# Slot one-hot moved from the vector engine to the scalar engine in the edge-sort pipeline, with the rank scan split and node, deviation and place steps rescheduled

A Trainium2 kernel in raw Bass, reviewed for correctness before it was run.

## The reference

~~~python
import numpy as np
import jax
import jax.numpy as jnp
def _softmax(x, axis=-1):
    return jax.nn.softmax(x, axis=axis)
def _gelu(x):
    return jax.nn.gelu(x, approximate=True)
def _silu(x):
    return jax.nn.silu(x)
def _sigmoid(x):
    return jax.nn.sigmoid(x)
def _layernorm(x, axis=-1, eps=1e-05):
    m = jnp.mean(x, axis=axis, keepdims=True)
    v = jnp.var(x, axis=axis, keepdims=True)
    return (x - m) / jnp.sqrt(v + eps)
def _scatter_add(tgt, idx, src, axis=0):
    return tgt.at[idx].add(src)
def _segment_sum(src, seg, n):
    return jax.ops.segment_sum(src, seg, n)
kernel_name = 'mk_gnn_resnorm_d2_gnn_r8_ce1a88'
def setup_inputs(seed: int=0):
    np.random.seed(seed)
    _w = jnp.asarray
    def _rec_inputs():
        import jax
        import jax.numpy as jnp
        _gk = jax.random.key(seed)
        x = -0.0003713 + 1 * jax.random.normal(jax.random.fold_in(_gk, 1), (6250, 256), jnp.float32)
        _s = jax.random.randint(jax.random.fold_in(_gk, 2), (100000,), 0, 6250, jnp.int32)
        _d = jax.random.randint(jax.random.fold_in(_gk, 3), (100000,), 0, 6250, jnp.int32)
        _loop = jnp.arange(6250, dtype=jnp.int32)
        src = jnp.concatenate([_s, _d, _loop])
        dst = jnp.concatenate([_d, _s, _loop])
        _o = jnp.argsort(dst, stable=True)
        src = src[_o]
        dst = dst[_o]
        edge_attr_128 = -0.000128692 + 0.999872 * jax.random.normal(jax.random.fold_in(_gk, 12), (206250, 128), jnp.float32)
        edge_attr_64 = -5.3897e-05 + 0.999841 * jax.random.normal(jax.random.fold_in(_gk, 13), (206250, 64), jnp.float32)
        return (x, src, dst, edge_attr_128, edge_attr_64)
    x, src, dst, edge_attr_128, edge_attr_64 = _rec_inputs()
    def _L0_gnn_setup():
        import jax, jax.numpy as jnp
        import numpy as np
        N_NODES = 6250
        N_EDGES = 50000
        D_NODE = 256
        D_EDGE = 64
        LN_EPS = 1e-06
        def _layer_norm(x, scale, bias):
            mu = jnp.mean(x, axis=-1, keepdims=True)
            var = jnp.mean(jnp.square(x - mu), axis=-1, keepdims=True)
            return (x - mu) * jax.lax.rsqrt(var + LN_EPS) * scale + bias
        def _glorot(key, shape):
            fan_in, fan_out = shape
            std = jnp.sqrt(2.0 / (fan_in + fan_out))
            return std * jax.random.normal(key, shape, dtype=jnp.float32)
        def _relu_mlp_skip(x, Ws, bs):
            n = len(Ws)
            for i, (W, b) in enumerate(zip(Ws, bs)):
                y = x @ W + b
                if i < n - 1:
                    y = jax.nn.relu(y)
                x = x + y if y.shape[-1] == x.shape[-1] else y
            return x
        key = jax.random.key(seed)
        ks = jax.random.split(key, 10)
        inp = {'nodes': jax.random.normal(ks[0], (N_NODES, D_NODE), dtype=jnp.float32), 'edges': jax.random.normal(ks[1], (N_EDGES, D_EDGE), dtype=jnp.float32), 'senders': jax.random.randint(ks[2], (N_EDGES,), 0, N_NODES, dtype=jnp.int32), 'receivers': jax.random.randint(ks[3], (N_EDGES,), 0, N_NODES, dtype=jnp.int32), 'W_message': _glorot(ks[4], (D_NODE + D_EDGE, D_NODE)), 'mlp_W0': _glorot(ks[5], (D_NODE, D_NODE)), 'mlp_b0': jnp.zeros((D_NODE,), jnp.float32), 'mlp_W1': _glorot(ks[6], (D_NODE, D_NODE)), 'mlp_b1': jnp.zeros((D_NODE,), jnp.float32), 'mlp_W2': _glorot(ks[7], (D_NODE, D_NODE)), 'mlp_b2': jnp.zeros((D_NODE,), jnp.float32), 'ln_aggr_scale': jnp.ones((D_NODE,), jnp.float32), 'ln_aggr_bias': jnp.zeros((D_NODE,), jnp.float32), 'ln_out_scale': jnp.ones((D_NODE,), jnp.float32), 'ln_out_bias': jnp.zeros((D_NODE,), jnp.float32)}
        return inp
    _L0_gnn_all = _L0_gnn_setup()
    _L0_gnn_in = {k: v for k, v in _L0_gnn_all.items() if k in ('W_message', 'mlp_W0', 'mlp_b0', 'mlp_W1', 'mlp_b1', 'mlp_W2', 'mlp_b2', 'ln_aggr_scale', 'ln_aggr_bias', 'ln_out_scale', 'ln_out_bias')}
    del _L0_gnn_all
    def _L1_gnn_setup():
        import jax, jax.numpy as jnp
        import numpy as np
        SLOPE = 0.2
        N_NODES = 1250
        N_EDGES = 40000
        D_NODE = 256
        D_EDGE = 128
        D_HID = 256
        key = jax.random.key(seed)
        ks = jax.random.split(key, 10)
        node_features = jax.random.normal(ks[0], (N_NODES, D_NODE), dtype=jnp.float32)
        edge_features = jax.random.normal(ks[1], (N_EDGES, D_EDGE), dtype=jnp.float32)
        edge_index = jax.random.randint(ks[2], (2, N_EDGES), 0, N_NODES, dtype=jnp.int64)
        def lin(k, fan_in, fan_out):
            lim = 1.0 / np.sqrt(fan_in)
            kw, kb = jax.random.split(k)
            W = jax.random.uniform(kw, (fan_in, fan_out), minval=-lim, maxval=lim, dtype=jnp.float32)
            b = jax.random.uniform(kb, (fan_out,), minval=-lim, maxval=lim, dtype=jnp.float32)
            return (W, b)
        w_W, w_b = lin(ks[3], D_NODE, D_HID)
        ew_W, ew_b = lin(ks[4], D_EDGE, D_HID)
        a_W, a_b = lin(ks[5], 3 * D_HID, 1)
        return {'node_features': node_features, 'edge_features': edge_features, 'edge_index': edge_index, 'w_W': w_W, 'w_b': w_b, 'ew_W': ew_W, 'ew_b': ew_b, 'a_W': a_W, 'a_b': a_b}
    _L1_gnn_all = _L1_gnn_setup()
    _L1_gnn_in = {k: v for k, v in _L1_gnn_all.items() if k in ('w_W', 'w_b', 'ew_W', 'ew_b', 'a_W', 'a_b')}
    del _L1_gnn_all
    return {'x': x, 'src': src, 'dst': dst, 'edge_attr_128': edge_attr_128, 'edge_attr_64': edge_attr_64, 'L0_gnn_W_message': _L0_gnn_in['W_message'], 'L0_gnn_mlp_W0': _L0_gnn_in['mlp_W0'], 'L0_gnn_mlp_b0': _L0_gnn_in['mlp_b0'], 'L0_gnn_mlp_W1': _L0_gnn_in['mlp_W1'], 'L0_gnn_mlp_b1': _L0_gnn_in['mlp_b1'], 'L0_gnn_mlp_W2': _L0_gnn_in['mlp_W2'], 'L0_gnn_mlp_b2': _L0_gnn_in['mlp_b2'], 'L0_gnn_ln_aggr_scale': _L0_gnn_in['ln_aggr_scale'], 'L0_gnn_ln_aggr_bias': _L0_gnn_in['ln_aggr_bias'], 'L0_gnn_ln_out_scale': _L0_gnn_in['ln_out_scale'], 'L0_gnn_ln_out_bias': _L0_gnn_in['ln_out_bias'], 'L1_gnn_w_W': _L1_gnn_in['w_W'], 'L1_gnn_w_b': _L1_gnn_in['w_b'], 'L1_gnn_ew_W': _L1_gnn_in['ew_W'], 'L1_gnn_ew_b': _L1_gnn_in['ew_b'], 'L1_gnn_a_W': _L1_gnn_in['a_W'], 'L1_gnn_a_b': _L1_gnn_in['a_b']}
def reference(x, src, dst, edge_attr_128, edge_attr_64, L0_gnn_W_message, L0_gnn_mlp_W0, L0_gnn_mlp_b0, L0_gnn_mlp_W1, L0_gnn_mlp_b1, L0_gnn_mlp_W2, L0_gnn_mlp_b2, L0_gnn_ln_aggr_scale, L0_gnn_ln_aggr_bias, L0_gnn_ln_out_scale, L0_gnn_ln_out_bias, L1_gnn_w_W, L1_gnn_w_b, L1_gnn_ew_W, L1_gnn_ew_b, L1_gnn_a_W, L1_gnn_a_b):
    import jax
    import jax.numpy as jnp
    def _L0_gnn_ref(nodes, edges, senders, receivers, W_message, mlp_W0, mlp_b0, mlp_W1, mlp_b1, mlp_W2, mlp_b2, ln_aggr_scale, ln_aggr_bias, ln_out_scale, ln_out_bias):
        import jax, jax.numpy as jnp
        import numpy as np
        N_NODES = 6250
        N_EDGES = 50000
        D_NODE = 256
        D_EDGE = 64
        LN_EPS = 1e-06
        def _layer_norm(x, scale, bias):
            mu = jnp.mean(x, axis=-1, keepdims=True)
            var = jnp.mean(jnp.square(x - mu), axis=-1, keepdims=True)
            return (x - mu) * jax.lax.rsqrt(var + LN_EPS) * scale + bias
        def _glorot(key, shape):
            fan_in, fan_out = shape
            std = jnp.sqrt(2.0 / (fan_in + fan_out))
            return std * jax.random.normal(key, shape, dtype=jnp.float32)
        def _relu_mlp_skip(x, Ws, bs):
            n = len(Ws)
            for i, (W, b) in enumerate(zip(Ws, bs)):
                y = x @ W + b
                if i < n - 1:
                    y = jax.nn.relu(y)
                x = x + y if y.shape[-1] == x.shape[-1] else y
            return x
        total_nodes = nodes.shape[0]
        sender_features = nodes[senders]
        msg_in = jnp.concatenate([sender_features, edges], axis=-1)
        messages = msg_in @ W_message
        agg = jax.ops.segment_sum(messages, receivers, num_segments=total_nodes)
        h = _layer_norm(jax.nn.relu(agg) + nodes, ln_aggr_scale, ln_aggr_bias)
        nodes_out = _relu_mlp_skip(h, [mlp_W0, mlp_W1, mlp_W2], [mlp_b0, mlp_b1, mlp_b2])
        nodes_new = _layer_norm(nodes + nodes_out, ln_out_scale, ln_out_bias)
        return nodes_new
    def _L1_gnn_ref(node_features, edge_features, edge_index, w_W, w_b, ew_W, ew_b, a_W, a_b):
        import jax, jax.numpy as jnp
        import numpy as np
        SLOPE = 0.2
        N_NODES = 1250
        N_EDGES = 40000
        D_NODE = 256
        D_EDGE = 128
        D_HID = 256
        N = node_features.shape[0]
        lrelu = lambda x: jax.nn.leaky_relu(x, negative_slope=SLOPE)
        h = lrelu(node_features @ w_W + w_b)
        edge_h = lrelu(edge_features @ ew_W + ew_b)
        tgt = edge_index[0]
        nbr = edge_index[1]
        h_i = h[tgt]
        h_j = h[nbr]
        e_ij = jnp.concatenate([h_i, h_j, edge_h], axis=-1) @ a_W + a_b
        seg_max = jax.ops.segment_max(e_ij, tgt, num_segments=N)
        ex = jnp.exp(e_ij - seg_max[tgt])
        seg_sum = jax.ops.segment_sum(ex, tgt, num_segments=N)
        alpha = ex / seg_sum[tgt]
        msg = alpha * h_j
        out = jax.ops.segment_sum(msg, tgt, num_segments=N)
        return lrelu(out)
    edge_index = jnp.stack([src, dst])
    x = _layernorm(x + _L0_gnn_ref(x, edge_attr_64, src, dst, L0_gnn_W_message, L0_gnn_mlp_W0, L0_gnn_mlp_b0, L0_gnn_mlp_W1, L0_gnn_mlp_b1, L0_gnn_mlp_W2, L0_gnn_mlp_b2, L0_gnn_ln_aggr_scale, L0_gnn_ln_aggr_bias, L0_gnn_ln_out_scale, L0_gnn_ln_out_bias), axis=-1)
    x = _layernorm(x + _L1_gnn_ref(x, edge_attr_128, edge_index, L1_gnn_w_W, L1_gnn_w_b, L1_gnn_ew_W, L1_gnn_ew_b, L1_gnn_a_W, L1_gnn_a_b), axis=-1)
    return x
_drawn_inputs = setup_inputs
def setup_inputs(seed=0):
    import zlib
    import numpy as np
    out = dict(_drawn_inputs(seed))
    spreads = {'L0_gnn_mlp_b0': (0.0, 0.276),
     'L0_gnn_mlp_b1': (0.0, 0.342),
     'L0_gnn_mlp_b2': (0.0, 0.336),
     'L0_gnn_ln_aggr_scale': (1.0, 0.2),
     'L0_gnn_ln_aggr_bias': (0.0, 0.1),
     'L0_gnn_ln_out_scale': (1.0, 0.2),
     'L0_gnn_ln_out_bias': (0.0, 0.1)}
    factors = {'edge_attr_128': 6.929, 'L1_gnn_ew_W': 7.481, 'L1_gnn_ew_b': 37.354, 'L1_gnn_a_W': 5.187}
    for name, (base, spread) in spreads.items():
        noise = np.random.default_rng([zlib.crc32(name.encode()), seed]).standard_normal(out[name].shape)
        drawn = base * np.exp(spread * noise) if base else spread * noise
        out[name] = jnp.asarray(drawn.astype(out[name].dtype))
    for name, factor in factors.items():
        out[name] = (out[name] * factor).astype(out[name].dtype)
    return out
~~~

## The kernel before

This version passed the check below.

Parts that the change does not touch are left out, as marked.

~~~python
from contextlib import ExitStack
import concourse.bass as bass
from concourse import mybir
ALU = mybir.AluOpType
ACT = mybir.ActivationFunctionType
F32 = mybir.dt.float32
BF16 = mybir.dt.bfloat16
I32 = mybir.dt.int32
U32 = mybir.dt.uint32
U16 = mybir.dt.uint16
AX = mybir.AxisListType
P = 128
GC = 4
TURN = 4
L = 16
U = 2
TILES = L * U
EB = 4
SUMS = (5, 5, 5, 4, 4, 4, 4, 4)
HR = 4
SA = sum(SUMS)
NB_SUMS = len(SUMS)
SLOPE = 0.2
LN_EPS = 1e-6
RES_EPS = 1e-5
MASKED = -1e38
LOWEST = -1e37
# ... lines 28 to 36 left out
def build(nc, a, n_nodes, n_edges):
    z = sizes(n_nodes, n_edges)
    NT, NB, GP, RT, EP, NPM, NCH = (z[n] for n in ("tiles", "blocks", "gp", "rec_tiles", "passes", "most_passes", "chunks"))
    USED, NTA = z["used"], z["sum_tiles"]
    NH = NB + 1
    D = a["x"].shape[1]
    DE0 = a["edge64"].shape[2]
    W0 = D + DE0
    KC = D // P
    HW = D + 2
    NS = NT // L
    NGC = RT // GC
    RC = -(-(RT + P) // P)
    SPAN = RC * P * P
    DUMP = RT * P
    FAR = 4096.0
    DST = 1 << (NB * P - 1).bit_length()
    NBP = NB + NB % 2
    N2 = 2 * NBP
    assert N2 <= P
    nodetab = nc.dram_tensor("nodetab", [NH * P, HW], F32, kind="Internal").ap()
    x1_rows = nc.dram_tensor("x1_rows", [NH * P, D], F32, kind="Internal").ap()
    recs = nc.dram_tensor("recs", [2 * SPAN, 1], F32, kind="Internal").ap()
    with ExitStack() as top:
        def sb(name, shape, dt=F32, ctx=top):
            return ctx.enter_context(nc.sbuf_tensor(name, shape, dt))
        def sem(name, ctx=top):
            return ctx.enter_context(nc.semaphore(name))
# ... lines 65 to 70 left out
        def stage_sem(name):
            return nc.alloc_semaphore(name=name)
        banks = [top.enter_context(nc.psum_tensor(f"bank{i}", [P, 512], F32)) for i in range(8)]
        opened = sem("opened")
        def wait_alone(eng, *waits):
            waits = [(on, eng.to_reg(count)) for on, count in waits]
            eng.wait_ge(opened, 1)
            for on, count in waits:
                eng.wait_ge(on, count)
        def in_pairs(t):
            return t.rearrange("p t (c w) -> p t c w", w=2)
        def pairs_over(row, many):
            pairs = row.rearrange("p (c w) -> p c w", w=2)
            return pairs.unsqueeze(1).to_broadcast([P, many, row.shape[1] // 2, 2])
        def over_pairs(two, wide):
            return two.unsqueeze(2).to_broadcast([P, two.shape[1], wide // 2, 2])
        iota = sb("iota", [P, P])
# ... lines 88 to 95 left out
        dump = sb("dump", [P, 1])
        q_start = sb("q_start", [P, NS], I32)
        q_end = sb("q_end", [P, NS], I32)
        redo = sb("redo", [P, 1], I32)
        passes = sb("passes", [P, 1], I32)
        below_bf = sb("below_bf", [P, P], BF16)
        ident_bf = sb("ident_bf", [P, P], BF16)
        ones_bf = sb("ones_bf", [P, P], BF16)
        iota_one = sb("iota_one", [P, P])
        one_up = sb("one_up", [P, P], BF16)
        iota_b = sb("iota_b", [P, NBP], BF16)
        p_all = sb("p_all", [P, NH])
        mid = top.enter_context(ExitStack())
        hi_f = sb("hi_f", [P, NT], BF16, mid)
        key = sb("key", [P, 3, NT], BF16, mid)
        r_all = sb("r_all", [P, NT + TILES], F32, mid)
        early = top.enter_context(ExitStack())
        dst_f = sb("dst_f", [P, NTA], F32, early)
        src_i = sb("src_i", [P, NTA], I32, early)
# ... lines 115 to 117 left out
        with ExitStack() as ctx:
# ... lines 119 to 185 left out
            PACK = 512 // NB
            PIECES = [(n, c, min(512, NPM - c)) for n in range(2) for c in range(0, NPM, 512)]
# ... lines 188 to 233 left out
            def _(dve):
# ... lines 235 to 251 left out
                link(v.tensor_copy(gnum_c[:], gnum_ci[:]))
                link(v.tensor_copy(iota_h[:], iota_i[:, 0:NH]))
                link(v.tensor_scalar(steps[:], iota_i[:, 0:NCH], float(SA), None, ALU.mult))
                link(v.tensor_scalar(ident[:], iota[:], lane[:, 0:1], None, ALU.is_equal))
                link(v.tensor_scalar(below_bf[:], iota[:], lane[:, 0:1], None, ALU.is_gt))
                link(v.memset(iota_b[:], -1.0))
                link(v.tensor_copy(iota_b[:, 0:NB], iota_i[:, 0:NB]))
                link(v.tensor_copy(ident_bf[:], ident[:]))
                link(v.tensor_scalar(iota_one[:], iota[:], 1.0, None, ALU.add))
                link(v.tensor_copy(one_up[:], iota_one[:]))
                link(v.tensor_tensor(pick[:], ident[:, 0:NB], ident[:, NBP:NBP + NB], ALU.add))
                link(v.tensor_scalar(upper_half[:], lane[:], float(NBP), float(SPAN), ALU.is_ge, ALU.mult))
                link(v.tensor_scalar(dump[:], lane[:], float(P), float(DUMP), ALU.mult, ALU.add))
                link(v.tensor_tensor(dump[:], dump[:], upper_half[:], ALU.add))
                dve.wait_ge(idx_in, 4 * 16)
                link(v.tensor_reduce(gmin[:], dst_g[:], AX.X, ALU.min))
                link(v.tensor_reduce(gmax[:], dst_g[:], AX.X, ALU.max))
                for g in (gmin, gmax):
                    link(v.tensor_copy(blk_i[:], g[:]))
                    link(v.tensor_scalar(blk_i[:], blk_i[:], 7, None, ALU.logical_shift_right))
                    link(v.tensor_copy(g[:], blk_i[:]))
                def over_blocks(t):
                    return t.unsqueeze(1).to_broadcast([P, NB, GP])
                d_all = iota_h[:, 0:NB].unsqueeze(2).to_broadcast([P, NB, GP])
                link(v.tensor_tensor(le[:], over_blocks(gmin[:]), d_all, ALU.is_le))
                link(v.tensor_tensor(ge[:], over_blocks(gmax[:]), d_all, ALU.is_ge))
# ... lines 278 to 334 left out
                for g in range(NS):
                    if g >= 2:
                        dve.wait_ge(counted, g - 1)
                    v.tensor_tensor(in_pairs(here[g % 2][:]), pairs_over(iota_b[:], L),
                                    over_pairs(hi_two[:, g * L:(g + 1) * L, :], NBP), ALU.is_equal).then_inc(here_ready, 1)
                dve.wait_ge(kept, -(-NS // PACK))
                shift = (GC * P).bit_length() - 1
# ... lines 342 to 384 left out
        with ExitStack() as ctx:
# ... lines 386 to 396 left out
            hot = [sb(f"hot{u}", [P, max(SUMS), P], F32, ctx) for u in range(HR)]
            picked = [sb(f"picked{j}", [P, max(SUMS)], I32, ctx) for j in range(NB_SUMS)]
            rel = sb("rel", [P, SA], F32, ctx)
            base_cur = sb("base_cur", [P, 1], F32, ctx)
            go = sb("go", [P, 1], F32, ctx)
            feats = sb("feats", [P, 2 * EB * P], F32, ctx)
            unused = sb("unused", [P, EB, D + 2], BF16, ctx)
            a_relu = sb("a_relu", [P, D + 2], F32, ctx)
            r_cur = sb("r_cur", [P, TILES], F32, ctx)
            hf = sb("hf", [P, NB * U, L + 1], BF16, ctx)
            keep = sb("keep", [P, NB * U, L + 1], BF16, ctx)
            upto = sb("upto", [P, NB * U, L + 1], BF16, ctx)
            iota_bt = sb("iota_bt", [P, NB, TILES], BF16, ctx)
            fold = sb("fold", [P, NB * U, L // 2], BF16, ctx)
            hb = sb("hb", [P, TILES, NBP], BF16, ctx)
            rank = sb("rank", [P, TILES], BF16, ctx)
            rank_two = sb("rank_two", [P, TILES, 2], BF16, ctx)
            key_two = sb("key_two", [P, 3, TILES, 2], BF16, ctx)
            r_two = sb("r_two", [P, 3, TILES, 2], BF16, ctx)
            slot = sb("slot", [P, TILES, P], BF16, ctx)
            tagged = sb("tagged", [P, TILES, 3, 2, NBP], BF16, ctx)
            sorted_bf = sb("sorted_bf", [P, 3, N2], BF16, ctx)
            r_rest = sb("r_rest", [P, TILES], F32, ctx)
            out_rows = [sb(f"out_rows{u}", [P, P], F32, ctx) for u in range(U)]
            at_now = [sb(f"at_now{u}", [P, 1], I32, ctx) for u in range(U)]
            x_blk = sb("x_blk", [P, D], F32, ctx)
# ... lines 423 to 443 left out
            o = {n: sem(n, ctx) for n in (
                "y_ready", "logit_ready", "hf_ready", "hb_ready", "tri_ready", "tri_kept", "scanned", "masked", "ranked",
                "slot_ready", "tagged_ready", "sorted", "rows_ready", "at_ready", "summed", "hot_ready",
                "picked_ready", "tot_ready", "base_ready", "rel_ready", "go_ready", "keys_ready", "folded", "packed", "turned", "parts_ready")}
            rows_out = sem("rows_out", ctx)
            nx = {n: sem("n_" + n, ctx) for n in (
                "x", "s", "sps", "st", "agg", "h0", "h0ps", "h0t", "y0", "y1", "y2", "act0", "act1", "act2",
                "res0", "res1", "res2", "back", "x1", "x1ps", "x1t", "hid", "tab", "tab_out", "x1_out", "dve", "p", "var", "std")}
            block = ctx.enter_context(nc.Block())
            TR, TRI = banks[6][:, 0:(KC + 1) * P], banks[6][:, (KC + 1) * P:(KC + 1) * P + NB * U]
            ND, YT = banks[7][:, 0:D], banks[7][:, D:2 * D]
            SORT, TURNED, S_PS = banks[4][:, 0:3 * N2], banks[4][0:N2, 3 * N2:3 * N2 + P], banks[5][:, 0:W0]
            assert 3 * N2 + P <= 512
            Y0, LOG0, SUM0 = 2 * EB, EB, NB_SUMS
            STARTS = [sum(SUMS[:j]) for j in range(NB_SUMS)]
            BATCH = [j for j, n in enumerate(SUMS) for _ in range(n)]
            FIRST, LAST = 3, 30
            SUM_AT = [FIRST + s * (LAST - FIRST + 1) // SA for s in range(SA)]
            def count_of(eng):
                return eng.value_load(passes[0:1, 0:1], min_val=EP, max_val=NPM - 1)
            def block_at(eng, p):
                return eng.value_load(block_i[:, bass.ds(p, 1)], min_val=0, max_val=NB)
            def tile_at(eng, p):
# ... lines 467 to 470 left out
            def _(sp):
# ... lines 472 to 492 left out
                with sp.Fori(0, n) as p:
# ... lines 494 to 496 left out
                    for c in range(TILES // EB):
                        sp.wait_ge(o["y_ready"], p * TILES + (c * EB - EB + Y0))
                        sp.dma_start(feats[:, c % 2 * EB * P:(c % 2 + 1) * EB * P],
                                     a["edge128"][:, bass.ds(e * (TILES * P) + c * EB * P, EB * P)]).then_inc(f_in[c % 2], 16)
                        j, at = c, STARTS[c]
                        sp.wait_ge(o["summed"], p * NB_SUMS + (j + 1))
                        sp.dma_start(rows[:, at:at + SUMS[j], D:W0], a["edge64"][:, bass.ds(t0 + at, SUMS[j]), :]).then_inc(e_in[j], 16)
                load_x(n)
                wait_alone(sp, (nx["tab_out"], n * 16 + 16))
            W_LOADS = 1 + 3 + 6 + 1 + KC * 5 + 1 + 3
            @block.gpsimd
            def _(pool):
# ... lines 509 to 513 left out
                def gathers(p, *batches):
                    for j in batches:
                        wait_alone(pool, (o["picked_ready"], p * NB_SUMS + (j + 1)), (o["summed"], p * NB_SUMS + (j + 1)))
                        for s in range(SUMS[j]):
                            pool.indirect_dma_start(
# ... lines 519 to 535 left out
            def _(pe):
# ... lines 537 to 539 left out
                def edge(p, kk):
                    c = kk // EB
                    if kk % EB == 0:
                        pe.wait_ge(f_in[c % 2], p * (TILES // EB // 2 * 16) + (c // 2 + 1) * 16)
                    if kk % 2 == 0:
                        pe.wait_ge(o["logit_ready"], p * TILES + (kk - EB + 2 + LOG0))
                    y = banks[kk % EB][:, 0:D + 2]
                    f0 = kk % (2 * EB)
                    mm(y, feats[:, f0 * P:(f0 + 1) * P], w_edge[:], start=True, stop=False)
                    mm(y, ones_bf[:], b_parts[:], start=False, stop=True).then_inc(o["y_ready"], 1)
                def add_rows(p, kk):
                    for s in range(SA):
# ... lines 552 to 556 left out
                        if s == STARTS[j]:
                            size = SUMS[j] * 16
                            pe.wait_ge(x_in[j], p * size + size)
                            pe.wait_ge(e_in[j], p * 16 + 16)
                            pe.wait_ge(o["hot_ready"], p * NB_SUMS + (j + 1))
                        ins = mm(S_PS, hot[j % HR][:, s - STARTS[j], :], rows[:, s, :], start=(s == 0), stop=(s == SA - 1),
                                 skip_group_check=True)
                        if s == STARTS[j] + SUMS[j] - 1:
                            ins.then_inc(o["summed"], 1)
                def triangle(p):
                    pe.wait_ge(o["tot_ready"], p + 1)
                    pe.wait_ge(o["tri_kept"], p)
                    for u in range(U):
                        for n in range(2):
                            ins = mm(TRI[:, u * NB:(u + 1) * NB], below_bf[:], fold[:, u::U, n], start=(n == 0), stop=(n == 1))
                    ins.then_inc(o["tri_ready"], 1)
                def sort(w, u, tiles):
                    if tiles[0] == 0:
                        if u == 0:
                            pe.wait_ge(o["slot_ready"], w + 1)
                            pe.wait_ge(o["tagged_ready"], w + 1)
                        pe.wait_ge(o["rows_ready"], w * U + (u + U))
                    for t in tiles:
                        at = u * L + t
                        ins = mm(SORT, slot[:, at, :], tagged[:, at, :, :, :].rearrange("p n f b -> p (n f b)"), start=(t == 0),
                                 stop=(t == L - 1), skip_group_check=True)
                    if tiles[-1] == L - 1:
                        ins.then_inc(o["sorted"], 1)
                def turn_rows(w, u):
                    pe.wait_ge(o["packed"], w * U + (u + 1))
# ... lines 587 to 600 left out
                def turn(out, src, done):
                    for c in range(KC):
                        ins = nc.tensor.transpose(out[:, c * P:(c + 1) * P], src(c), ident[:])
                    ins.then_inc(nx[done], 1)
                def layer(n, before):
                    def fn(d):
                        pe.wait_ge(nx[before], d + 1)
# ... lines 608 to 651 left out
            def _(act):
# ... lines 653 to 655 left out
                def narrow(p):
                    act.wait_ge(o["hf_ready"], p + 1)
                    act.wait_ge(o["tagged_ready"], p + 1)
                    for u in range(U):
                        ins = s.copy(hb[:, u * L:(u + 1) * L, 0:NB], hf[:, u::U, 1:L + 1].rearrange("p b t -> p t b"))
                    ins.then_inc(o["hb_ready"], 1)
                def keep_triangle(p):
                    act.wait_ge(o["tri_ready"], p + 1)
                    for u in range(U):
                        ins = s.copy(hf[:, u::U, 0], TRI[:, u * NB:(u + 1) * NB])
                    ins.then_inc(o["tri_kept"], 1)
                def pack(w, u):
                    act.wait_ge(o["sorted"], w * U + (u + 1))
                    s.copy(sorted_bf[:].rearrange("p n c -> p (n c)"), SORT).then_inc(o["packed"], 1)
                def keep_rows(w, u):
                    act.wait_ge(o["turned"], w * U + (u + 1))
                    act.wait_ge(rows_out, w * (U * 16) + (u + 1) * 16)
                    s.copy(out_rows[u][0:N2, :], TURNED).then_inc(o["rows_ready"], 1)
                def take_s(d):
                    act.wait_ge(nx["sps"], d + 1)
                    s.copy(s_t[:, 0:KC * P], TR[:, 0:KC * P])
                    s.copy(s_t[0:DE0, KC * P:(KC + 1) * P], TR[0:DE0, KC * P:(KC + 1) * P]).then_inc(nx["st"], 1)
                def take_h0(d):
                    act.wait_ge(nx["h0ps"], d + 1)
                    s.copy(h_t[:].rearrange("p c n -> p (c n)"), TR[:, 0:KC * P]).then_inc(nx["h0t"], 1)
                def layer(n):
                    def fn(d):
                        act.wait_ge(nx[f"y{n}"], d + 1)
# ... lines 684 to 693 left out
                def take_p(d):
                    at = block_at(act, d)
                    act.wait_ge(nx["tab"], d + 1)
                    act.dma_start(nodetab[bass.ds(at * P, P), :], tab[:]).then_inc(nx["tab_out"], 16)
                    s.activation(p_all[:, bass.ds(at, 1)], p_cur[:], ACT.Identity, bias=ab_col[:, 0:1]).then_inc(nx["p"], 1)
                def deviation(*norms):
                    def fn(d):
                        for n in norms:
                            act.wait_ge(nx["var"], d * 3 + n + 1)
                            s.activation(std[:], mv[:, 1:2], ACT.Sqrt, bias=eps[n][:, 0:1]).then_inc(nx["std"], 1)
                    return fn
                node = {4: take_s, 6: deviation(0), 10: take_h0, 12: layer(0), 15: layer(1), 18: layer(2), 22: deviation(1, 2),
                        28: take_x1, 31: take_p}
                def body(p):
                    for kk in range(TILES):
                        if kk in (8, 16):
                            pack(p, (8, 16).index(kk))
                        if kk in (10, 18):
                            keep_rows(p, (10, 18).index(kk))
                        if kk == 10:
                            keep_triangle(p)
                        if kk in node:
                            node[kk](p)
                        if kk == 6:
                            narrow(p)
                n = count_of(act)
                with act.Fori(0, n) as p:
                    body(p)
                for u in range(U):
                    pack(n, u)
                    keep_rows(n, u)
                for kk in sorted(node):
                    node[kk](n)
                wait_alone(act, (nx["p"], n + 1), (nx["x1_out"], n * 16 + 16))
            @block.vector
            def _(dve):
# ... lines 730 to 773 left out
                def find(p, at):
                    dve.wait_ge(o["tri_ready"], p)
                    v.tensor_tensor(hf[:, :, 1:L + 1].rearrange("p (b u) t -> p b u t", u=U),
                                    hi_f[:, bass.ds(at, TILES)].rearrange("p (u t) -> p u t", u=U).unsqueeze(1).to_broadcast([P, NB, U, L]),
                                    iota_bt[:].rearrange("p b (u t) -> p b u t", u=U), ALU.is_equal).then_inc(o["hf_ready"], 1)
                def totals(p, n):
                    wide = L // 2 >> n
                    if n == 0:
                        wait_alone(dve, (o["hf_ready"], p + 1))
                        low, high = hf[:, :, 1:wide + 1], hf[:, :, wide + 1:L + 1]
                    else:
                        wait_alone(dve, (o["folded"], p * 2 + n))
                        low, high = fold[:, :, 0:wide], fold[:, :, wide:2 * wide]
                    v.tensor_tensor(fold[:, :, 0:wide], low, high, ALU.add).then_inc(o["folded" if n < 2 else "tot_ready"], 1)
                def scan(p):
                    wait_alone(dve, (o["tri_kept"], p + 1))
                    flat = "p b t -> p (b t)"
                    v.tensor_tensor_scan(upto[:].rearrange(flat), keep[:].rearrange(flat), hf[:].rearrange(flat), 0.0, ALU.mult,
                                         ALU.add).then_inc(o["scanned"], 1)
                def mask(p):
                    wait_alone(dve, (o["scanned"], p + 1))
                    v.tensor_tensor(upto[:, :, 1:L + 1], upto[:, :, 1:L + 1], hf[:, :, 1:L + 1], ALU.mult).then_inc(o["masked"], 1)
                HALF_NB = NB - NB // 2
                FOLDS = ((0, NB // 2, HALF_NB), (0, HALF_NB // 2, HALF_NB - HALF_NB // 2))
                LEFT = HALF_NB - HALF_NB // 2
                def fold_blocks(p, n):
                    wait_alone(dve, (o["masked"], p * 3 + n + 1))
                    lo, many, hi = (U * m for m in FOLDS[n])
                    v.tensor_tensor(upto[:, lo:lo + many, 1:L + 1], upto[:, lo:lo + many, 1:L + 1], upto[:, hi:hi + many, 1:L + 1],
                                    ALU.add).then_inc(o["masked"], 1)
                def rank_of(p):
                    wait_alone(dve, (o["masked"], p * 3 + 3))
                    with nc.allow_low_precision(reason="one whole number; those over 128 only have to stay over it"):
                        v.tensor_reduce(rank[:].rearrange("p (u t) -> p u t", u=U),
                                        upto[:, 0:LEFT * U, 1:L + 1].rearrange("p (b u) t -> p u t b", u=U), AX.X, ALU.add
                                        ).then_inc(o["ranked"], 1)
                def rank_pairs(p):
                    wait_alone(dve, (o["ranked"], p * 2 + 1))
                    v.tensor_copy(rank_two[:], rank[:].unsqueeze(2).to_broadcast([P, TILES, 2])).then_inc(o["ranked"], 1)
                def slots(p):
                    wait_alone(dve, (o["ranked"], p * 2 + 2), (o["sorted"], p * U + U))
                    v.tensor_tensor(in_pairs(slot[:]), pairs_over(one_up[:], TILES), over_pairs(rank_two[:], P), ALU.is_equal
                                    ).then_inc(o["slot_ready"], 1)
                def key_pairs(p, at):
                    v.tensor_copy(key_two[:], key[:, :, bass.ds(at, TILES)].unsqueeze(3).to_broadcast([P, 3, TILES, 2])
                                  ).then_inc(o["keys_ready"], 1)
                def tag_keys(p, n):
                    if n == 0:
                        wait_alone(dve, (o["keys_ready"], p + 1), (o["hb_ready"], p + 1), (o["sorted"], p * U + U))
                    v.tensor_tensor(in_pairs(tagged[:, :, n, 0, :]), in_pairs(hb[:]), over_pairs(key_two[:, n, :, :], NBP), ALU.mult)
                def upper(t):
                    return t[:].bitcast(BF16)[:, 1::2].unsqueeze(2).to_broadcast([P, TILES, 2])
                def split_logits(w, at):
                    wait_alone(dve, (o["logit_ready"], w * TILES + LOG0))
                    v.tensor_tensor(r_rest[:], r_cur[:], r_cur[:].bitcast(BF16)[:, 1::2], ALU.subtract).then_inc(o["parts_ready"], 1)
                    v.tensor_copy(r_all[:, bass.ds(at, TILES)], r_cur[:])
# ... lines 830 to 835 left out
                def tag_logits(w, n):
                    ins = v.tensor_tensor(in_pairs(tagged[:, :, n, 1, :]), in_pairs(hb[:]), over_pairs(r_two[:, n, :, :], NBP), ALU.mult)
                    if n == 2:
                        ins.then_inc(o["tagged_ready"], 1)
                def place(w, u, e):
                    dve.wait_ge(rows_out, w * (U * 16) + (u + 1) * 16)
                    v.tensor_copy(at_now[u][:], at_all[:, bass.ds(e * U + u, 1)]).then_inc(o["at_ready"], 1)
                def edge(p, kk):
                    dve.wait_ge(o["y_ready"], p * TILES + (kk + 1 + Y0))
                    v.scalar_tensor_tensor(unused[:, kk % EB, :], banks[kk % EB][:, 0:D + 2], 0.0, a_relu[:], ALU.max, ALU.mult,
                                           accum_out=r_cur[:, kk:kk + 1]).then_inc(o["logit_ready"], 1)
                def pick(p, j, tile):
                    if not isinstance(p, int):
                        dve.wait_ge(o["summed"], p * NB_SUMS + (j + 1))
                    v.tensor_copy(picked[j][:, 0:SUMS[j]], src_i[:, bass.ds(tile + STARTS[j], SUMS[j])]).then_inc(o["picked_ready"], 1)
                def base_of(p):
# ... lines 852 to 859 left out
                def one_hot(p, j):
                    if not isinstance(p, int):
                        dve.wait_ge(o["summed"], p * NB_SUMS + (j - HR + 1 + SUM0))
                    shape = [P, SUMS[j], P]
                    at = STARTS[j]
                    v.tensor_tensor(hot[j % HR][:, 0:SUMS[j], :], iota[:].unsqueeze(1).to_broadcast(shape),
                                    rel[:, at:at + SUMS[j]].unsqueeze(2).to_broadcast(shape), ALU.is_equal).then_inc(o["hot_ready"], 1)
                def take_sums(p):
                    dve.wait_ge(o["summed"], p * NB_SUMS + (NB_SUMS + SUM0))
                    dve.wait_ge(nx["sps"], p + 1)
                    wait_alone(dve, (o["go_ready"], p + 1))
                    v.scalar_tensor_tensor(s_cur[:], s_cur[:], go[:, 0:1], S_PS, ALU.mult, ALU.add).then_inc(nx["s"], 1)
                NDV = 16
# ... lines 873 to 880 left out
                def scaled(d, n):
                    dve.wait_ge(nx["std"], d * 3 + n + 1)
                    step(d, v.reciprocal(rstd[:], std[:]))
                def add_x(d):
                    dve.wait_ge(nx["agg"], d + 1)
                    dve.wait_ge(nx["x"], d * 16 + 16)
                    step(d, v.scalar_tensor_tensor(u2[:], ND[:, 0:D], 0.0, x_blk[:], ALU.max, ALU.add))
                    measure(d)
                def first_norm(d):
                    scaled(d, 0)
                    step(d, v.scalar_tensor_tensor(u2[:], u2[:], mv[:, 0:1], row["aggr_scale"], ALU.subtract, ALU.mult))
                    dve.wait_ge(nx["x1_out"], d * 16)
                    v.scalar_tensor_tensor(u_n[:], u2[:], rstd[:, 0:1], row["aggr_bias"], ALU.mult, ALU.add).then_inc(nx["h0"], 1)
                def residual(n):
                    def fn(d):
                        dve.wait_ge(nx[f"act{n}"], d + 1)
                        v.tensor_tensor(h_t[:], h_t[:], y_t, ALU.add).then_inc(nx[f"res{n}"], 1)
                    return fn
                def out_sum(d):
                    dve.wait_ge(nx["back"], d + 1)
                    step(d, v.tensor_tensor(u2[:], ND[:, 0:D], x_blk[:], ALU.add))
                    measure(d)
                def out_norm(d):
                    scaled(d, 1)
                    step(d, v.scalar_tensor_tensor(u2[:], u2[:], mv[:, 0:1], row["out_scale"], ALU.subtract, ALU.mult))
                    step(d, v.scalar_tensor_tensor(u2[:], u2[:], rstd[:, 0:1], row["out_bias"], ALU.mult, ALU.add))
                    step(d, v.tensor_tensor(u2[:], u2[:], x_blk[:], ALU.add))
                    measure(d)
                def last_norm(d):
                    scaled(d, 2)
                    dve.wait_ge(nx["p"], d)
# ... lines 912 to 914 left out
                    dve.wait_ge(nx["tab_out"], d * 16)
                    step(d, v.tensor_tensor(u2[:], ND[:, 0:D], row["w_b"], ALU.add))
                    step(d, v.scalar_tensor_tensor(tab[:, 0:D], u2[:], SLOPE, u2[:], ALU.mult, ALU.max))
                    step(d, v.tensor_tensor_reduce(u2[:], tab[:, 0:D], row["a_nbr"], 1.0, 0.0, ALU.mult, ALU.add,
                                                   tab[:, D:D + 1]))
                    step(d, v.tensor_tensor_reduce(u2[:], tab[:, 0:D], row["a_tgt"], 1.0, 0.0, ALU.mult, ALU.add,
                                                   p_cur[:]))
                    v.memset(stats[:], 0.0).then_inc(nx["tab"], 1)
                    assert count[0] == NDV, count[0]
                node = {5: add_x, 6: first_norm, 11: residual(0), 14: residual(1), 17: residual(2), 20: out_sum, 21: out_norm, 23: last_norm,
                        30: table}
                SUM_KK = [SUM_AT[s] for s in STARTS]
                pick_at = {(SUM_KK[j + 1] + 1 if j + 1 < NB_SUMS else TILES - 1): j for j in range(NB_SUMS)}
                hot_at = {SUM_KK[j - 2] + 1: j for j in range(2, NB_SUMS)}
                def body(p, e, tile):
                    at = e * TILES
                    split_logits(p, at)
                    for kk in range(TILES):
                        edge(p, kk)
                        if kk < 3:
                            tag_logits(p, kk)
                        if kk == 4:
                            find(p, at)
                        if 5 <= kk < 8:
                            totals(p, kk - 5)
                        if kk in (21, 29):
                            place(p, (21, 29).index(kk), e)
                        if kk == 10:
                            key_pairs(p, at)
                        if kk == 12:
                            scan(p)
                        if kk == 13:
                            mask(p)
                        if kk in (15, 16):
                            fold_blocks(p, kk - 15)
                        if kk == 17:
                            rank_of(p)
                        if kk == 18:
                            rank_pairs(p)
                        if kk == 19:
                            slots(p)
                        if kk in (20, 22, 24):
                            tag_keys(p, kk // 2 - 10)
                        if kk in hot_at:
                            one_hot(p, hot_at[kk])
                        if kk in pick_at:
                            pick(p + 1, pick_at[kk], tile)
                        if kk in node:
                            node[kk](p)
                        if kk == 24:
                            base_of(p + 1)
# ... lines 966 to 968 left out
                        if kk == 26:
                            one_hot(p + 1, 0)
                        if kk == 28:
                            one_hot(p + 1, 1)
                        if kk == 30:
                            take_sums(p)
                dve.sem_inc(o["y_ready"], Y0)
                dve.sem_inc(o["logit_ready"], LOG0)
                dve.sem_inc(o["summed"], SUM0)
                dve.sem_inc(o["slot_ready"], 1)
                dve.sem_inc(nx["s"], 1)
                for u in range(U):
                    v.tensor_copy(at_now[u][:], dump[:]).then_inc(o["at_ready"], 1)
                tile = tile_at(dve, 0)
                for j in range(NB_SUMS):
                    pick(0, j, tile)
                base_of(0)
                local(0, tile)
                one_hot(0, 0)
                one_hot(0, 1)
                n = count_of(dve)
                with dve.Fori(0, n) as p:
                    e = edges_at(dve, p)
                    tile = tile_at(dve, p + 1)
# ... lines 993 to 1004 left out
        with ExitStack() as ctx:
# ... lines 1006 to 1031 left out
            TRI, SORT = banks[6][:, 0:NB], banks[4][0:N2, 0:P]
# ... lines 1033 to 1041 left out
            def _(dve):
                v = nc.vector
                NG_STEPS = 8
# ... lines 1045 to 1047 left out
                def group(g):
# ... lines 1049 to 1057 left out
                    wait_alone(dve, (sorted_ready, q_now(g) + 1))
                    v.tensor_copy(hb[:], hf[:, :, 1:L + 1].rearrange("p b t -> p t b")).then_inc(found, 1)
                    wait_alone(dve, (tri_ready, g + 1))
                    step(v.tensor_copy(hf[:, :, 0], TRI))
# ... lines 1062 to 1073 left out
                def again(q):
                    wait_alone(dve, (sorted_ready, q + 1))
                    v.tensor_tensor(slot[:], iota_one[:].unsqueeze(1).to_broadcast([P, L, P]),
                                    rank[:].unsqueeze(2).to_broadcast([P, L, P]), ALU.is_equal).then_inc(slot_ready, 1)
                    wait_alone(dve, (slot_ready, q * 2 + 1))
                    v.tensor_scalar(rank[:], rank[:], -float(P), None, ALU.add).then_inc(slot_ready, 1)
                    wait_alone(dve, (slot_ready, q * 2 + 2))
                dve.sem_inc(sorted_ready, 1)
                dve.sem_inc(rows_ready, 1)
                redone(dve, group, again)
            @block.tensor
            def _(pe):
# ... lines 1086 to 1091 left out
                def again(q):
                    pe.wait_ge(slot_ready, q * 2 + 1)
                    pe.wait_ge(rows_ready, q + 1)
                    for t in range(L):
# ... lines 1096 to 1141 left out
        with ExitStack() as ctx:
# ... lines 1143 to 1159 left out
            T_PS, M_PS, O_PS = banks[0:2], banks[2:4], banks[4:6]
# ... lines 1161 to 1165 left out
            CHUNKS = [(n, c, min(4, RC - c)) for n in range(2) for c in range(0, RC, 4)]
# ... lines 1167 to 1181 left out
            BEST, NEW, REST, DIAG = (4, 1), (4, 2), (4, 3), (4, 4)
            DECAY, KEPT = (2, 1), (2, 2)
# ... lines 1184 to 1268 left out
            def _(act):
# ... lines 1270 to 1277 left out
                def decays(i, u):
                    wait_group(act, max_steps, i, u, step=NEW)
                    here = m_all[:, bass.ds(block_of(act, i, u), 1)]
                    s.activation(decay[u][:], m_new[u][:], ACT.Exp, scale=-1.0, bias=here).then_inc(decay_steps[u], 1)
                    wait_alone(act, (decay_steps[u], i * DECAY[0] + DECAY[1]))
                    s.activation(here, m_new[u][:], ACT.Identity).then_inc(decay_steps[u], 1)
# ... lines 1284 to 1295 left out
            def _(dve):
# ... lines 1297 to 1310 left out
                dve.sem_inc(decoded, 1)
                def mask(i, u):
                    dve.wait_ge(x_ready[u], i)
                    for k in range(GC):
# ... lines 1315 to 1321 left out
                def maximum(i, u, first):
                    wait_group(dve, turned, i, u)
                    v.tensor_reduce(best[u][:], T_PS[u % 2][:, :], AX.X, ALU.max).then_inc(max_steps[u], 1)
                    d = block_of(dve, i, u)
                    p_here = p_all[:, bass.ds(d, 1)]
# ... lines 1327 to 1360 left out
        with ExitStack() as ctx:
# ... lines 1362 to 1380 left out
            LAST = n_nodes - (NB - 1) * P
            SPANS = [(b, min(b + 7, NB)) for b in range(0, NB, 7)]
# ... lines 1383 to 1401 left out
            def _(act):
                s = nc.scalar
                def scale(c):
                    b0, b1 = SPANS[c]
                    for b in range(b0, b1):
                        ins = s.activation(o_all[:, b, 0:D], o_all[:, b, 0:D], ACT.Identity, scale=inv[:, b:b + 1])
                    ins.then_inc(scaled, 1)
                def deviation(c):
                    b0, b1 = SPANS[c]
                    act.wait_ge(var_ready, c + 1)
                    s.activation(std[:, b0:b1], mv[:, b0:b1, 1], ACT.Sqrt, bias=eps[:, 0:1]).then_inc(std_ready, 1)
                def finish(c):
                    b0, b1 = SPANS[c]
# ... lines 1415 to 1493 left out
def kernel(**inputs):
# ... lines 1495 to 1500 left out
    a = {k: nc.dram_tensor(f"in_{k}", v.shape, mybir.dt.from_np(v.dtype), kind="ExternalInput").ap()
         for k, v in arrays.items()}
    a["out"] = nc.dram_tensor("out", inputs["x"].shape, F32, kind="ExternalOutput").ap()
# ... lines 1504 to 1507 left out
~~~

## The change

The one-hot `slot` matrix that sorts each pass of edges was a large vector-engine compare. It is now built on the scalar engine as `relu(1 - |rank - iota_one|)`, in eight chunks of four tiles. The rank therefore stays in fp32 as a per-partition bias, and `one_up`, `rank_two` and `rank_pairs` go away. The prefix scan is cut into four pieces and its mask into two, so that no long vector instruction holds up the per-tile logits. `place`, `deviation`, `out_norm` and `last_norm` are moved to iterations that fit the new load.

~~~diff
--- before.py
+++ after.py
@@ -101,9 +101,8 @@
         below_bf = sb("below_bf", [P, P], BF16)
         ident_bf = sb("ident_bf", [P, P], BF16)
         ones_bf = sb("ones_bf", [P, P], BF16)
         iota_one = sb("iota_one", [P, P])
-        one_up = sb("one_up", [P, P], BF16)
         iota_b = sb("iota_b", [P, NBP], BF16)
         p_all = sb("p_all", [P, NH])
         mid = top.enter_context(ExitStack())
         hi_f = sb("hi_f", [P, NT], BF16, mid)
@@ -257,9 +256,8 @@
                 link(v.memset(iota_b[:], -1.0))
                 link(v.tensor_copy(iota_b[:, 0:NB], iota_i[:, 0:NB]))
                 link(v.tensor_copy(ident_bf[:], ident[:]))
                 link(v.tensor_scalar(iota_one[:], iota[:], 1.0, None, ALU.add))
-                link(v.tensor_copy(one_up[:], iota_one[:]))
                 link(v.tensor_tensor(pick[:], ident[:, 0:NB], ident[:, NBP:NBP + NB], ALU.add))
                 link(v.tensor_scalar(upper_half[:], lane[:], float(NBP), float(SPAN), ALU.is_ge, ALU.mult))
                 link(v.tensor_scalar(dump[:], lane[:], float(P), float(DUMP), ALU.mult, ALU.add))
                 link(v.tensor_tensor(dump[:], dump[:], upper_half[:], ALU.add))
@@ -408,10 +406,9 @@
             upto = sb("upto", [P, NB * U, L + 1], BF16, ctx)
             iota_bt = sb("iota_bt", [P, NB, TILES], BF16, ctx)
             fold = sb("fold", [P, NB * U, L // 2], BF16, ctx)
             hb = sb("hb", [P, TILES, NBP], BF16, ctx)
-            rank = sb("rank", [P, TILES], BF16, ctx)
-            rank_two = sb("rank_two", [P, TILES, 2], BF16, ctx)
+            rank = sb("rank", [P, TILES], F32, ctx)
             key_two = sb("key_two", [P, 3, TILES, 2], BF16, ctx)
             r_two = sb("r_two", [P, 3, TILES, 2], BF16, ctx)
             slot = sb("slot", [P, TILES, P], BF16, ctx)
             tagged = sb("tagged", [P, TILES, 3, 2, NBP], BF16, ctx)
@@ -453,9 +450,9 @@
             TR, TRI = banks[6][:, 0:(KC + 1) * P], banks[6][:, (KC + 1) * P:(KC + 1) * P + NB * U]
             ND, YT = banks[7][:, 0:D], banks[7][:, D:2 * D]
             SORT, TURNED, S_PS = banks[4][:, 0:3 * N2], banks[4][0:N2, 3 * N2:3 * N2 + P], banks[5][:, 0:W0]
             assert 3 * N2 + P <= 512
-            Y0, LOG0, SUM0 = 2 * EB, EB, NB_SUMS
+            Y0, LOG0, SUM0, SLOT0 = 2 * EB, EB, NB_SUMS, 2 * TILES // EB
             STARTS = [sum(SUMS[:j]) for j in range(NB_SUMS)]
             BATCH = [j for j, n in enumerate(SUMS) for _ in range(n)]
             FIRST, LAST = 3, 30
             SUM_AT = [FIRST + s * (LAST - FIRST + 1) // SA for s in range(SA)]
@@ -572,9 +569,9 @@
                     ins.then_inc(o["tri_ready"], 1)
                 def sort(w, u, tiles):
                     if tiles[0] == 0:
                         if u == 0:
-                            pe.wait_ge(o["slot_ready"], w + 1)
+                            pe.wait_ge(o["slot_ready"], w * SLOT0 + SLOT0)
                             pe.wait_ge(o["tagged_ready"], w + 1)
                         pe.wait_ge(o["rows_ready"], w * U + (u + U))
                     for t in tiles:
                         at = u * L + t
@@ -663,8 +660,18 @@
                     act.wait_ge(o["tri_ready"], p + 1)
                     for u in range(U):
                         ins = s.copy(hf[:, u::U, 0], TRI[:, u * NB:(u + 1) * NB])
                     ins.then_inc(o["tri_kept"], 1)
+                def slots(p, c):
+                    if c == 0:
+                        act.wait_ge(o["ranked"], p + 1)
+                        act.wait_ge(o["sorted"], p * U + U)
+                    for t in range(c * EB, (c + 1) * EB):
+                        ins = s.activation(slot[:, t, :], iota_one[:], ACT.Abs, bias=rank[:, t:t + 1], scale=-1.0)
+                    ins.then_inc(o["slot_ready"], 1)
+                    act.wait_ge(o["slot_ready"], p * SLOT0 + (SLOT0 + c * 2 + 1))
+                    near = slot[:, c * EB:(c + 1) * EB, :]
+                    s.activation(near, near, ACT.Relu, bias=1.0, scale=-1.0).then_inc(o["slot_ready"], 1)
                 def pack(w, u):
                     act.wait_ge(o["sorted"], w * U + (u + 1))
                     s.copy(sorted_bf[:].rearrange("p n c -> p (n c)"), SORT).then_inc(o["packed"], 1)
                 def keep_rows(w, u):
@@ -701,9 +708,9 @@
                         for n in norms:
                             act.wait_ge(nx["var"], d * 3 + n + 1)
                             s.activation(std[:], mv[:, 1:2], ACT.Sqrt, bias=eps[n][:, 0:1]).then_inc(nx["std"], 1)
                     return fn
-                node = {4: take_s, 6: deviation(0), 10: take_h0, 12: layer(0), 15: layer(1), 18: layer(2), 22: deviation(1, 2),
+                node = {4: take_s, 6: deviation(0), 10: take_h0, 12: layer(0), 15: layer(1), 18: layer(2), 21: deviation(1), 23: deviation(2),
                         28: take_x1, 31: take_p}
                 def body(p):
                     for kk in range(TILES):
                         if kk in (8, 16):
@@ -715,8 +722,11 @@
                         if kk in node:
                             node[kk](p)
                         if kk == 6:
                             narrow(p)
+                        if kk in (20, 22, 24, 25):
+                            slots(p, (20, 22, 24, 25).index(kk) * 2)
+                            slots(p, (20, 22, 24, 25).index(kk) * 2 + 1)
                 n = count_of(act)
                 with act.Fori(0, n) as p:
                     body(p)
                 for u in range(U):
@@ -784,37 +794,33 @@
                     else:
                         wait_alone(dve, (o["folded"], p * 2 + n))
                         low, high = fold[:, :, 0:wide], fold[:, :, wide:2 * wide]
                     v.tensor_tensor(fold[:, :, 0:wide], low, high, ALU.add).then_inc(o["folded" if n < 2 else "tot_ready"], 1)
-                def scan(p):
-                    wait_alone(dve, (o["tri_kept"], p + 1))
-                    flat = "p b t -> p (b t)"
-                    v.tensor_tensor_scan(upto[:].rearrange(flat), keep[:].rearrange(flat), hf[:].rearrange(flat), 0.0, ALU.mult,
-                                         ALU.add).then_inc(o["scanned"], 1)
-                def mask(p):
-                    wait_alone(dve, (o["scanned"], p + 1))
-                    v.tensor_tensor(upto[:, :, 1:L + 1], upto[:, :, 1:L + 1], hf[:, :, 1:L + 1], ALU.mult).then_inc(o["masked"], 1)
+                SCANS = tuple(NB * U * n // 4 for n in range(5))
+                def scan(p, n):
+                    if n == 0:
+                        wait_alone(dve, (o["tri_kept"], p + 1))
+                    flat, piece = "p b t -> p (b t)", slice(SCANS[n], SCANS[n + 1])
+                    v.tensor_tensor_scan(upto[:, piece, :].rearrange(flat), keep[:, piece, :].rearrange(flat), hf[:, piece, :].rearrange(flat),
+                                         0.0, ALU.mult, ALU.add).then_inc(o["scanned"], 1)
+                def mask(p, n):
+                    wait_alone(dve, (o["scanned"], p * 4 + (n * 2 + 2)))
+                    piece = slice(SCANS[n * 2], SCANS[n * 2 + 2])
+                    v.tensor_tensor(upto[:, piece, 1:L + 1], upto[:, piece, 1:L + 1], hf[:, piece, 1:L + 1], ALU.mult
+                                    ).then_inc(o["masked"], 1)
                 HALF_NB = NB - NB // 2
                 FOLDS = ((0, NB // 2, HALF_NB), (0, HALF_NB // 2, HALF_NB - HALF_NB // 2))
                 LEFT = HALF_NB - HALF_NB // 2
                 def fold_blocks(p, n):
-                    wait_alone(dve, (o["masked"], p * 3 + n + 1))
+                    wait_alone(dve, (o["masked"], p * 4 + n + 2))
                     lo, many, hi = (U * m for m in FOLDS[n])
                     v.tensor_tensor(upto[:, lo:lo + many, 1:L + 1], upto[:, lo:lo + many, 1:L + 1], upto[:, hi:hi + many, 1:L + 1],
                                     ALU.add).then_inc(o["masked"], 1)
                 def rank_of(p):
-                    wait_alone(dve, (o["masked"], p * 3 + 3))
-                    with nc.allow_low_precision(reason="one whole number; those over 128 only have to stay over it"):
-                        v.tensor_reduce(rank[:].rearrange("p (u t) -> p u t", u=U),
-                                        upto[:, 0:LEFT * U, 1:L + 1].rearrange("p (b u) t -> p u t b", u=U), AX.X, ALU.add
-                                        ).then_inc(o["ranked"], 1)
-                def rank_pairs(p):
-                    wait_alone(dve, (o["ranked"], p * 2 + 1))
-                    v.tensor_copy(rank_two[:], rank[:].unsqueeze(2).to_broadcast([P, TILES, 2])).then_inc(o["ranked"], 1)
-                def slots(p):
-                    wait_alone(dve, (o["ranked"], p * 2 + 2), (o["sorted"], p * U + U))
-                    v.tensor_tensor(in_pairs(slot[:]), pairs_over(one_up[:], TILES), over_pairs(rank_two[:], P), ALU.is_equal
-                                    ).then_inc(o["slot_ready"], 1)
+                    wait_alone(dve, (o["masked"], p * 4 + 4))
+                    v.tensor_reduce(rank[:].rearrange("p (u t) -> p u t", u=U),
+                                    upto[:, 0:LEFT * U, 1:L + 1].rearrange("p (b u) t -> p u t b", u=U), AX.X, ALU.add
+                                    ).then_inc(o["ranked"], 1)
                 def key_pairs(p, at):
                     v.tensor_copy(key_two[:], key[:, :, bass.ds(at, TILES)].unsqueeze(3).to_broadcast([P, 3, TILES, 2])
                                   ).then_inc(o["keys_ready"], 1)
                 def tag_keys(p, n):
@@ -920,9 +926,9 @@
                     step(d, v.tensor_tensor_reduce(u2[:], tab[:, 0:D], row["a_tgt"], 1.0, 0.0, ALU.mult, ALU.add,
                                                    p_cur[:]))
                     v.memset(stats[:], 0.0).then_inc(nx["tab"], 1)
                     assert count[0] == NDV, count[0]
-                node = {5: add_x, 6: first_norm, 11: residual(0), 14: residual(1), 17: residual(2), 20: out_sum, 21: out_norm, 23: last_norm,
+                node = {5: add_x, 6: first_norm, 11: residual(0), 14: residual(1), 17: residual(2), 20: out_sum, 22: out_norm, 24: last_norm,
                         30: table}
                 SUM_KK = [SUM_AT[s] for s in STARTS]
                 pick_at = {(SUM_KK[j + 1] + 1 if j + 1 < NB_SUMS else TILES - 1): j for j in range(NB_SUMS)}
                 hot_at = {SUM_KK[j - 2] + 1: j for j in range(2, NB_SUMS)}
@@ -936,24 +942,20 @@
                         if kk == 4:
                             find(p, at)
                         if 5 <= kk < 8:
                             totals(p, kk - 5)
-                        if kk in (21, 29):
-                            place(p, (21, 29).index(kk), e)
+                        if kk in (9, 13):
+                            place(p, (9, 13).index(kk), e)
                         if kk == 10:
                             key_pairs(p, at)
-                        if kk == 12:
-                            scan(p)
-                        if kk == 13:
-                            mask(p)
-                        if kk in (15, 16):
-                            fold_blocks(p, kk - 15)
-                        if kk == 17:
+                        if 12 <= kk < 16:
+                            scan(p, kk - 12)
+                        if kk in (14, 16):
+                            mask(p, kk // 2 - 7)
+                        if kk in (17, 18):
+                            fold_blocks(p, kk - 17)
+                        if kk == 19:
                             rank_of(p)
-                        if kk == 18:
-                            rank_pairs(p)
-                        if kk == 19:
-                            slots(p)
                         if kk in (20, 22, 24):
                             tag_keys(p, kk // 2 - 10)
                         if kk in hot_at:
                             one_hot(p, hot_at[kk])
@@ -974,9 +976,9 @@
                             take_sums(p)
                 dve.sem_inc(o["y_ready"], Y0)
                 dve.sem_inc(o["logit_ready"], LOG0)
                 dve.sem_inc(o["summed"], SUM0)
-                dve.sem_inc(o["slot_ready"], 1)
+                dve.sem_inc(o["slot_ready"], SLOT0)
                 dve.sem_inc(nx["s"], 1)
                 for u in range(U):
                     v.tensor_copy(at_now[u][:], dump[:]).then_inc(o["at_ready"], 1)
                 tile = tile_at(dve, 0)
~~~

## The check

The check is the build for the chip, then a run in the instruction-level simulator with its race detector on. The run must end, and the outputs must be finite and agree with the reference within bounds. The ways it can end:

A. it passes
B. a data race: two accesses to the same memory (SBUF, PSUM or DRAM) that nothing orders, a PSUM bank conflict among them
C. a semaphore race: a wait that different increments can meet, or an increment or clear that is not ordered with a wait and can change what the wait sees
D. deadlock or hang: instructions wait on each other for ever, whether the build finds the cycle, the simulator stops, or the run times out
E. NaN or inf turns up in an output or on the way
F. wrong values: finite, but they differ from the reference by more than the check allows
G. a read of memory that was never written or still holds another tile's data, or an access out of bounds
H. the build refuses the kernel: no space, an operand or instruction that the hardware rules do not allow, or a check of the builder such as low-precision accumulation
I. the chip stops the program with an error

## The review, before the run

**`slot_ready` counts.** `SLOT0 = 2 * TILES // EB` is 16.
- Each trip makes 8 chunks with two increments each, so 16 per trip on top of the initial `sem_inc(..., SLOT0)`.
- Chunk c waits for `16p + 16 + 2c + 1`. That needs every earlier Abs and Relu plus its own Abs.
- `sort(w)` waits for `16w + 16`, which is the seed plus w full trips.
- DVE seeds and ACT increments. ACT's first increment follows `ranked >= 1` and `sorted >= 2`, so it cannot satisfy PE's first wait early.
- The calls at 20, 22, 24 and 25 cover c = 0..7.

**`slot` reuse.** PE reads it in `sort(p, 0..1)`. ACT overwrites it after `act.wait_ge(o["sorted"], p * U + U)`, when both sorts of the trip are done. Relu works in place after waiting for its own Abs. Chunks are disjoint.

**`rank` reuse.** DVE's `rank_of(p+1)` must not overwrite `rank` while ACT's Abs of trip p reads it.
- No direct wait exists.
- ACT waits for every Abs through `slot_ready` before it reaches `keep_triangle(p+1)`.
- `scan(p+1, 0)` waits for `tri_kept >= p + 2`, and `rank_of` follows. Ordered.

**`upto` reuse.** DVE no longer waits on `ranked`. ACT does, before `keep_triangle(p+1)`, so the same chain orders `scan(p+1)` after `rank_of(p)` has read.

**Scan pieces.** With NB = 49, `SCANS` is 0, 24, 49, 73, 98.
- Every piece starts on a (block, half) row. Restarting from 0.0 is right if `keep` is zero in column 0. The old flat scan needed that already.
- `mask(0)` at 14 waits for `4p+2` and touches rows 0..48, while `scan(2)` writes rows 49..72. They are disjoint.
- `mask(1)` waits for `4p+4`. `masked` now counts four per trip, and the waits at 2, 3 and 4 match.

**Deadlock.**
- ACT 20 needs DVE 19. DVE up to 19 needs only ACT up to 18.
- `deviation(1)` at 21 needs `out_sum` at DVE 20. `out_norm` at 22 needs ACT 21. `deviation(2)` at 23 needs DVE 22. `last_norm` at 24 needs ACT 23. There is no cycle, and the single `std` stays ordered through `var`.
- The sorted tails keep this order.
- PE's transpose of x1 is hidden. It would have to stand before PE's edge 24 to lock with `last_norm` at 24, which is unlikely with `take_x1` at 28.

**`place` at 9 and 13.** This place deserves the least trust, because the Pool program is hidden.
- The wait `w * 32 + (u + 1) * 16` is unchanged and protects `at_now[u]`.
- `keep_rows(w, u)` uses the same count. `rows_ready` must be seeded with 2 for `sort(0)`, so scatter (w, u) appears to carry rows and addresses from trip w-1.
- `gathers(w)` waits on picks made in trip w-1, so Pool need not wait for DVE's later steps in trip w.
- The old ACT order already forbade scatter (w, 0) from needing DVE 12 or later, since `tri_kept` sits behind `keep_rows(w, 0)`. It forbade scatter (w, 1) from needing DVE 17 or later.
- Only a Pool order that puts `gathers(w+1, 2)`, picked at DVE 16, before scatter (w, 1) would lock at 13. The counts make that improbable.

**Numerics.** Ranks and `iota_one` are integers. Abs gives 0 exactly on a match and at least 1 otherwise, and bf16 rounding keeps it at least 1. So `relu(1 - x)` is exactly 1 or 0. Ranks above 128 match no column.

**Operands.** The bias is an fp32 `[P, 1]` column. The literal `bias=1.0` is new next to the `eps` tiles used elsewhere. The Trainium skill, "ScalarE: Activation LUTs", allows an immediate or pointer bias and lists abs and relu in every table set. `iota_one` was written by DVE long before `ranked`. SBUF use falls slightly.

A 0.80, B 0.05, C 0.03, D 0.05, E 0.01, F 0.02, G 0.01, H 0.02, I 0.01

Forecast: A

## The result

The version passed the check. It also gave the right result on a Trainium2 chip.

## Why

The pass covers the build, the race detector, finite outputs and agreement with the reference. The result on the chip was right too. No run with a part left out is shown, so the slips named below are read from the code and were not run.

**`slot_ready`.** `SLOT0` is 2 * 32 // 4 = 16. ACT makes eight chunks per trip, each with one increment after its four Abs activations and one after its Relu, so each trip adds 16. `pe.wait_ge(o["slot_ready"], w * SLOT0 + SLOT0)` is met by the seed plus w whole trips. ACT starts writing `slot` only after `act.wait_ge(o["sorted"], p * U + U)`, when both sorts of the trip have read the old contents.

**Abs before Relu.** The Relu reads and writes the bytes its own Abs calls have just produced, on the same engine. The wait for `p * SLOT0 + (SLOT0 + c * 2 + 1)` counts both increments of every earlier chunk and this chunk's Abs. With `c + 1` in place of `c * 2 + 1`, chunk 1 would wait for two increments. Chunk 0 already supplies two, so the Relu would not have waited for its Abs (not run).

**`rank` and `upto`.** DVE no longer waits on `ranked`, so the next trip's writes are held back by way of ACT. The wait for the last chunk shows that every Abs has read `rank`. It precedes `keep_triangle(p+1)` in ACT's order. `scan(p+1, 0)` waits for `tri_kept`, and `rank_of(p+1)` comes after that scan. A second chain leads to the same place: `pack(p+1, 0)` at ACT 8 waits for a sort that waits for all 16 increments of trip p, and it too precedes `keep_triangle(p+1)`.

**The cut scan.** With NB = 49 the cuts are 0, 24, 49, 73, 98. All fall on whole (block, half) rows, and each piece starts from 0.0. That fits a `keep` that resets at column 0, whose fill is left out. Four scans match `p * 4 + (n * 2 + 2)`. Two masks and two folds make four increments of `masked`, which match the waits for +2, +3 and +4. Had the stride stayed at 3 with four increments, later trips would have found the count already reached, and the folds would not have waited for their masks (not run).

**Order of steps.**
- In code order ACT has `layer(2)` at 18, slots from 20, `deviation(1)` at 21 and `deviation(2)` at 23.
- DVE has `residual(2)` at 17, `rank_of` at 19, `out_sum` at 20, `out_norm` at 22 and `last_norm` at 24.
- DVE up to 19 needs ACT only up to 18: `residual(2)` at 17 waits for `layer(2)` at 18. From ACT 20 on, each wait between these listed steps of the two engines points back to a lower-numbered step of the other.
- Slots placed ahead of `layer(2)` would have locked. ACT would wait there for `rank_of` at DVE 19, while DVE stood earlier, at 17, waiting for `act2` from the `layer(2)` behind ACT's wait (not run).

**Numbers.** Both `rank` and `iota_one` hold whole numbers. Equal values give 0 and then 1. All others give at least 1, which bf16 rounding does not take below 1, so Relu gives 0. A rank over 128 stays over 128 and selects no column.

**Not settled.** The Pool program and parts of PE's order are left out. That `place` at 9 and 13 does not lock is shown by the run, not derived from printed lines. The `slot` contents read by the first sort, before any chunk is made, also rest on lines left out.

## On a chip

A simulator pass leaves open whether the table-evaluated Abs and Relu give exactly 0 and 1 on silicon; the Trainium skill, "ScalarE: Activation LUTs", lists relu and abs in every table set and with a budget of 1 ULP. The run on the chip gave the right result, so for the inputs used any departure from 0 and 1 did not spoil it; that does not settle other inputs or other timings.

## The review in hindsight

The forecast was right. The step that decided it was following the two buffers whose direct waits had gone: "ACT waits for every Abs through `slot_ready` before it reaches `keep_triangle(p+1)`", then `tri_kept`, `scan`, `rank_of`. The counts for `slot_ready`, `scanned` and `masked` were worked with numbers, and the moved node steps were checked in order on both engines.

One small gap remains. For `place` at 9 the review leaned on the old order, which rules out only needs at "DVE 12 or later". Steps between 9 and 12 were not counted. The printed lines speak against the likeliest case: `gathers(w+1, 0)` needs the pick made at DVE 8 and the first batch of sums, which `SUM_AT` ends at PE step 6. It was right to call this area the least trusted, since the Pool order is not printed.

## What to carry to other kernels

When a step moves to another engine, list each buffer it reads or writes and find the new chain that holds back the next trip's writer, even where it runs through a third buffer's semaphore. When one instruction becomes several, recount the increments per trip and check the stride of every wait. Keep a completion wait or an explicit drain between dependent instructions on the vector or the scalar engine: the Trainium skill, "VectorE: DVE Perf Modes", reports stale reads without such a wait.
